# Piecewise loading and splitting of the first step, a longer PE warm-up, and a reordered last pair of steps

A Trainium2 kernel in raw Bass, reviewed for correctness before it was run.

## The reference

~~~python
import numpy as np
import jax
import jax.numpy as jnp
def _softmax(x, axis=-1):
    return jax.nn.softmax(x, axis=axis)
def _gelu(x):
    return jax.nn.gelu(x, approximate=True)
def _silu(x):
    return jax.nn.silu(x)
def _sigmoid(x):
    return jax.nn.sigmoid(x)
def _layernorm(x, axis=-1, eps=1e-05):
    m = jnp.mean(x, axis=axis, keepdims=True)
    v = jnp.var(x, axis=axis, keepdims=True)
    return (x - m) / jnp.sqrt(v + eps)
def _scatter_add(tgt, idx, src, axis=0):
    return tgt.at[idx].add(src)
def _segment_sum(src, seg, n):
    return jax.ops.segment_sum(src, seg, n)
kernel_name = 'mk_rec_standalone_d1_rec_r8_7edb0b'
def setup_inputs(seed: int=0):
    np.random.seed(seed)
    _w = jnp.asarray
    def _rec_inputs():
        import jax
        import jax.numpy as jnp
        _rk = jax.random.key(seed)
        r_x = -0.000520686 + 1.00062 * jax.random.normal(jax.random.fold_in(_rk, 1), (512, 2, 1024), jnp.float32)
        return r_x
    r_x = _rec_inputs()
    def _L0_rec_setup():
        import jax, jax.numpy as jnp
        import numpy as np
        B, L, D, F = (1024, 2, 1024, 4096)
        key = jax.random.key(seed)
        k1, k2, k3 = jax.random.split(key, 3)
        scale = 1.0 / np.sqrt(D)
        x = jax.random.normal(k1, (B, L, D), dtype=jnp.float32)
        W_enc = jax.random.normal(k2, (L, D, F), dtype=jnp.float32) * scale
        b_enc = jnp.zeros((F,), dtype=jnp.float32)
        W_dec = jax.random.normal(k3, (L, F, D), dtype=jnp.float32) * scale
        b_dec = jnp.zeros((L, D), dtype=jnp.float32)
        return {'x': x, 'W_enc': W_enc, 'b_enc': b_enc, 'W_dec': W_dec, 'b_dec': b_dec}
    _L0_rec_all = _L0_rec_setup()
    _L0_rec_in = {k: v for k, v in _L0_rec_all.items() if k in ('W_enc', 'b_enc', 'W_dec', 'b_dec')}
    del _L0_rec_all
    return {'r_x': r_x, 'L0_rec_W_enc': _L0_rec_in['W_enc'], 'L0_rec_b_enc': _L0_rec_in['b_enc'], 'L0_rec_W_dec': _L0_rec_in['W_dec'], 'L0_rec_b_dec': _L0_rec_in['b_dec']}
def reference(r_x, L0_rec_W_enc, L0_rec_b_enc, L0_rec_W_dec, L0_rec_b_dec):
    import jax
    import jax.numpy as jnp
    def _L0_rec_ref(x, W_enc, b_enc, W_dec, b_dec):
        import jax, jax.numpy as jnp
        import numpy as np
        B, L, D, F = (1024, 2, 1024, 4096)
        f = jax.nn.relu(jnp.einsum('bld,ldf->bf', x, W_enc) + b_enc)
        x_hat = jnp.einsum('bf,lfd->bld', f, W_dec) + b_dec
        return x_hat
    y = _L0_rec_ref(r_x, L0_rec_W_enc, L0_rec_b_enc, L0_rec_W_dec, L0_rec_b_dec)
    return y
_drawn_inputs = setup_inputs
def setup_inputs(seed=0):
    import zlib
    import numpy as np
    out = dict(_drawn_inputs(seed))
    spreads = {'L0_rec_b_enc': (0.0, 0.1), 'L0_rec_b_dec': (0.0, 0.1)}
    factors = {}
    for name, (base, spread) in spreads.items():
        noise = np.random.default_rng([zlib.crc32(name.encode()), seed]).standard_normal(out[name].shape)
        drawn = base * np.exp(spread * noise) if base else spread * noise
        out[name] = jnp.asarray(drawn.astype(out[name].dtype))
    for name, factor in factors.items():
        out[name] = (out[name] * factor).astype(out[name].dtype)
    return out
~~~

## The kernel before

This version passed the check below.

~~~python
from contextlib import ExitStack
import concourse.bass as bass
from concourse import mybir
def autoencoder_kernel(nc, xT, w_enc, b_enc, w_dec, b_dec, outT):
    F32 = mybir.dt.float32
    F32R = mybir.dt.float32r
    ACT = mybir.ActivationFunctionType
    ALU = mybir.AluOpType
    P = 128
    K, B = xT.shape
    LAYERS, F, D = w_dec.shape
    HB = B // 2
    C = 512
    PAIRS = 8
    RAW = 4
    WARM = 8
    assert LAYERS == 2 and K == 2 * PAIRS * P and B == 512 and D == 2 * C and F == 8 * C
    RUNS = [("enc1", True, 4, 0), ("enc2", False, 4, 0), ("dec1", False, 2, 0),
            ("dec2", True, 2, 0), ("dec3", True, 2, PAIRS), ("dec4", False, 2, PAIRS)]
    CHUNKS = [(r, kind, four, c, base) for r, (kind, four, n, base) in enumerate(RUNS) for c in range(n)]
    STEPS = len(CHUNKS) * PAIRS
    RUN_FIRST = [PAIRS * next(n for n, ch in enumerate(CHUNKS) if ch[0] == r) for r in range(len(RUNS))]
    RUN_LAST = [PAIRS * max(n for n, ch in enumerate(CHUNKS) if ch[0] == r) for r in range(len(RUNS))]
    FOUR = [CHUNKS[s // PAIRS][2] for s in range(STEPS)]
    BLOCKS = []
    for s in range(STEPS):
        before = BLOCKS[-1][1] if s else 0
        BLOCKS.append((before + 2, before + (4 if FOUR[s] else 3)))
    COPIES = {"enc1": 3, "enc2": 0, "dec1": 3, "dec2": 2, "dec3": 2, "dec4": 0}
    SUMS = {"enc1": 3, "enc2": 4, "dec1": 0, "dec2": 7, "dec3": 7, "dec4": 4}
    COPIED = [sum(COPIES[ch[1]] for ch in CHUNKS[:n]) for n in range(len(CHUNKS) + 1)]
    SUMMED = [sum(SUMS[ch[1]] for ch in CHUNKS[:n]) for n in range(len(CHUNKS) + 1)]
    FREES = {"enc1": [(True, 1), (True, 2), (True, 3), (False, 1)],
             "enc2": [(False, 2), (False, 3), (False, 4)],
             "dec4": [(False, 2), (False, 3), (False, 4)],
             "dec1": [(True, 1), (True, 2), (True, 3)],
             "dec2": [(True, 1), (True, 2), (False, 1), (False, 3)],
             "dec3": [(True, 1), (True, 2), (False, 1), (False, 3)]}
    def dve_sums_of(s):
        return 3 if FOUR[s] else 1
    W_SUMS = [0]
    for s in range(STEPS):
        W_SUMS.append(W_SUMS[-1] + dve_sums_of(s))
    TILE_STEP = [1, 2, 3, 4, 5, 5, 6, 6]
    TILED = [n for n, ch in enumerate(CHUNKS)
             if n and (CHUNKS[n - 1][1] == "enc2" or CHUNKS[n - 1][1] == "dec4")]
    def form_step(r, i):
        return i - 1 if r == 0 else RUN_LAST[r - 1] + i + 2
    FORMS_AT = {}
    for r in range(len(RUNS)):
        for i in range(PAIRS):
            FORMS_AT.setdefault(form_step(r, i), []).append((r, i))
    w_enc = w_enc.rearrange("l d (h f) -> (l d) h f", h=2)
    w_dec = w_dec.rearrange("l f d -> f l d")
    x_pairs = xT.rearrange("(h i p) b -> p i h b", h=2, p=P)
    with ExitStack() as ctx:
        def sbuf(name, shape, dt=F32):
            return ctx.enter_context(nc.sbuf_tensor(name, shape, dt))
        def sem(name):
            return ctx.enter_context(nc.semaphore(name))
        place = sbuf("place", [P, 76, HB])
        forms = sbuf("forms", [P, PAIRS, 2, 4, HB], F32R)
        w_raw = sbuf("w_raw", [P, RAW, 4 * C])
        w_split = sbuf("w_split", [P, 2, 2, 2, 2 * C], F32R)
        s_sum = sbuf("s_sum", [P, 2, HB])
        ident = sbuf("ident", [P, P])
        zeros = sbuf("zeros", [P, C], mybir.dt.bfloat16)
        b_enc_sb = sbuf("b_enc_sb", [P, F // P])
        b_dec_sb = sbuf("b_dec_sb", [P, LAYERS * D // P])
        sums = ctx.enter_context(nc.psum_tensor("sums", [P, 8, C], F32))
        w_loaded = [sem(f"w_loaded{s}") for s in range(RAW)]
        x_loaded = [sem(f"x_loaded{i}") for i in range(PAIRS + 1)]
        bias_loaded = sem("bias_loaded")
        zeros_set = sem("zeros_set")
        ident_set = sem("ident_set")
        w_sums_done = sem("w_sums_done")
        hi_done = sem("hi_done")
        lo_done = sem("lo_done")
        form_begun = sem("form_begun")
        form_summed = sem("form_summed")
        form_hi = sem("form_hi")
        form_lo = sem("form_lo")
        multiplied = sem("multiplied")
        copied = sem("copied")
        summed = sem("summed")
        transposed = sem("transposed")
        tile_out = sem("tile_out")
        tail_out = [sem("tail_out_act"), sem("tail_out_dve")]
        stored = sem("stored")
        T_PLACE = 72
        X_PLACE = [56, 60, 64, 68, 0, 4, T_PLACE, 48]
        X_AGAIN = 0
        def pair_place(r, i):
            if r < 2:
                return (X_AGAIN if r == 1 and i == PAIRS - 1 else X_PLACE[i]), 2
            q = i + RUNS[r][3]
            return (q // 4) * 16 + (q % 4) * 2, 8
        def whole(block):
            return place[:, block:block + 4, :].rearrange("p (m h) b -> p m (h b)", m=2)
        def out_place(n):
            _, kind, _, c, _ = CHUNKS[n]
            if kind in ("enc1", "enc2"):
                a, b = 8 * (1 + 2 * c), 8 * (2 + 2 * c)
                return a, b, a + 4, b + 4
            if c == 0:
                return 64, (T_PLACE if kind == "dec1" else 16), 20, 68
            return 0, 8, 12, 4
        U2, U3 = 24, 28
        OUT_PLACE = 32
        TAIL_BANK = [6, 7, 0, 1, 2, 3, 4, 5]
        def w_pos(s, p, n=1):
            return w_raw[:, s % RAW, p * C:(p + n) * C]
        def split(s, q, part):
            n = 2 if q == 0 or FOUR[s] else 1
            return w_split[:, s % 2, q, part, 0:n * C]
        def banks(p):
            return sums[:, 2 * p:2 * p + 2, :]
        def form_counts(r, i):
            return r * PAIRS + i + 1
        block = ctx.enter_context(nc.Block())
        @block.sync
        def _(sp):
            def load_w(s):
                _, kind, four, c, base = CHUNKS[s // PAIRS]
                i = s % PAIRS + base
                cols = slice(c * C, (c + 1) * C)
                w, half = (w_enc, PAIRS) if kind in ("enc1", "enc2") else (w_dec, 2 * PAIRS)
                if s >= RAW:
                    sp.wait_ge(lo_done, 2 * (s - RAW + 1))
                top, low = i * P, (half + i) * P
                if four:
                    sp.dma_start(w_pos(s, 0, 2).rearrange("p (h f) -> p h f", h=2),
                                 w[top:top + P, :, cols]).then_inc(w_loaded[s % RAW], 16)
                    sp.dma_start(w_pos(s, 2, 2).rearrange("p (h f) -> p h f", h=2),
                                 w[low:low + P, :, cols]).then_inc(w_loaded[s % RAW], 16)
                else:
                    sp.dma_start(w_pos(s, 0), w[top:top + P, 1, cols]).then_inc(w_loaded[s % RAW], 16)
                    sp.dma_start(w_pos(s, 1, 2).rearrange("p (h f) -> p h f", h=2),
                                 w[low:low + P, :, cols]).then_inc(w_loaded[s % RAW], 16)
            def load_x(i, block, loaded):
                sp.dma_start(whole(block), x_pairs[:, i, :, :]).then_inc(loaded, 16)
            def store(e):
                for t in range(8):
                    if e == 0:
                        sp.wait_ge(tile_out, 32 + t + 1)
                    else:
                        sp.wait_ge(tail_out[t % 2], t // 2 + 1)
                    row = (t // 4) * D + e * C + (t % 4) * P
                    src = OUT_PLACE + e * 16 + 2 * t
                    sp.dma_start(outT[row:row + P, :], place[:, src:src + 2, :]).then_inc(stored, 16)
            for s in range(RAW):
                load_x(s, X_PLACE[s], x_loaded[s])
                load_w(s)
            sp.dma_start(b_enc_sb[:], b_enc).then_inc(bias_loaded, 16)
            sp.dma_start(b_dec_sb[:], b_dec).then_inc(bias_loaded, 16)
            for s in range(RAW, PAIRS):
                load_x(s, X_PLACE[s], x_loaded[s])
                load_w(s)
            again = form_step(1, 4) + RAW
            for s in range(PAIRS, STEPS):
                load_w(s)
                if s == again:
                    sp.wait_ge(form_lo, form_counts(1, 4))
                    load_x(PAIRS - 1, X_AGAIN, x_loaded[PAIRS])
            store(0)
            store(1)
            sp.wait_ge(stored, 16 * 16)
        @block.gpsimd
        def _(pool):
            nc.gpsimd.memset(ident[:], 0.0).then_inc(ident_set, 1)
            pool.wait_ge(ident_set, 1)
            nc.gpsimd.affine_select(out=ident[:], in_=ident[:], compare_op=ALU.not_equal, fill=1.0,
                                    base=0, pattern=[[-1, P]], channel_multiplier=1).then_inc(ident_set, 1)
        @block.scalar
        def _(act):
            def hi(s, q):
                act.wait_ge(w_loaded[s % RAW], 32 * (s // RAW + 1))
                act.wait_ge(w_sums_done, W_SUMS[s + 1])
                if s >= 2:
                    act.wait_ge(multiplied, BLOCKS[s - 2][q])
                n = 2 if q == 0 or FOUR[s] else 1
                nc.scalar.copy(split(s, q, 0), w_pos(s, 2 * q, n)).then_inc(hi_done, 1)
            def form_his(r, i):
                at, kh = pair_place(r, i)
                if r < 2:
                    act.wait_ge(x_loaded[PAIRS if r == 1 and i == PAIRS - 1 else i], 16)
                else:
                    act.wait_ge(tile_out, 16 if r < 4 else 32)
                if r > 0:
                    act.wait_ge(multiplied, BLOCKS[RUN_LAST[r - 1] + i][1])
                if RUNS[r][1]:
                    nc.scalar.copy(forms[:, i, 0, 0:3:2, :],
                                   place[:, at:at + kh + 2:kh + 1, :]).then_inc(form_hi, 1)
                    act.wait_ge(form_summed, form_counts(r, i))
                    nc.scalar.copy(forms[:, i, 0, 1:4:2, :], s_sum[:]).then_inc(form_hi, 1)
                else:
                    nc.scalar.copy(forms[:, i, 0, 1, :], place[:, at + kh, :]).then_inc(form_hi, 1)
                    act.wait_ge(form_summed, form_counts(r, i))
                    nc.scalar.copy(forms[:, i, 0, 0:3:2, :], s_sum[:]).then_inc(form_hi, 1)
            def copy_out(n, k):
                kind = CHUNKS[n][1]
                y11, y12, y21, y22 = out_place(n)
                if kind == "enc1":
                    dst, p = [(y11, 0), (y12, 1), (y21, 2)][k]
                    if n >= 2:
                        act.wait_ge(form_lo, form_counts(0, 7) if n == 2 else form_counts(1, 3))
                elif kind == "dec1":
                    dst, p = [(y22, 0), (y11, 1), (y12, 2)][k]
                    if n == 8:
                        act.wait_ge(transposed, 32)
                    else:
                        act.wait_ge(form_lo, form_counts(3, 3))
                else:
                    dst, p = [(U2, 0), (U3, 1)][k]
                    act.wait_ge(form_lo, form_counts(3, PAIRS - 1))
                    act.wait_ge(summed, SUMMED[n])
                act.wait_ge(multiplied, BLOCKS[n * PAIRS + PAIRS - 1][0] - 2 + p + 1)
                nc.scalar.copy(whole(dst), banks(p)).then_inc(copied, 1)
            def tile(t):
                c, j = t // 8, t % 8
                act.wait_ge(transposed, t + 1)
                src = sums[:, 6 + t % 2, :]
                if c < 4:
                    if t == 0:
                        act.wait_ge(bias_loaded, 32)
                        act.wait_ge(form_lo, form_counts(1, PAIRS - 1))
                    at = 16 * c + 2 * j
                    col = (j // 4) * (F // P // 2) + c * 4 + j % 4
                    nc.scalar.activation(place[:, at:at + 2, :], src, ACT.Relu,
                                         bias=b_enc_sb[:, col:col + 1]).then_inc(tile_out, 1)
                else:
                    if t == 32:
                        act.wait_ge(form_lo, form_counts(5, PAIRS - 1))
                    at = OUT_PLACE + 2 * j
                    col = (j // 4) * (D // P) + j % 4
                    nc.scalar.activation(place[:, at:at + 2, :], src, ACT.Identity,
                                         bias=b_dec_sb[:, col:col + 1]).then_inc(tile_out, 1)
            form_his(0, 0)
            for s in range(STEPS):
                n, k = s // PAIRS, s % PAIRS
                hi(s, 0)
                if n and k == 1 and COPIES[CHUNKS[n - 1][1]] > 2:
                    copy_out(n - 1, 2)
                hi(s, 1)
                if n and k == 0 and COPIES[CHUNKS[n - 1][1]] > 1:
                    copy_out(n - 1, 0)
                    copy_out(n - 1, 1)
                for r, i in FORMS_AT.get(s, ()):
                    form_his(r, i)
                for m in TILED:
                    for j in range(8):
                        if s == m * PAIRS + TILE_STEP[j] + 2:
                            tile(TILED.index(m) * 8 + j)
            for j in range(8):
                if TILE_STEP[j] + 2 >= PAIRS:
                    tile(32 + j)
            for j in range(0, 8, 2):
                act.wait_ge(transposed, 40 + j + 1)
                at = OUT_PLACE + 16 + 2 * j
                col = (j // 4) * (D // P) + 4 + j % 4
                nc.scalar.activation(place[:, at:at + 2, :], sums[:, TAIL_BANK[j], :], ACT.Identity,
                                     bias=b_dec_sb[:, col:col + 1]).then_inc(tail_out[0], 1)
        @block.vector
        def _(dve):
            def add(out, a, b, op=ALU.add):
                return nc.vector.tensor_tensor(out, a, b, op)
            def w_sums(s):
                first = W_SUMS[s]
                dve.wait_ge(w_loaded[s % RAW], 32 * (s // RAW + 1))
                dst, src = (1, 0) if FOUR[s] else (0, 2)
                add(w_pos(s, dst), w_pos(s, dst), w_pos(s, src)).then_inc(w_sums_done, 1)
                if not FOUR[s]:
                    return
                dve.wait_ge(w_sums_done, first + 1)
                add(w_pos(s, 3), w_pos(s, 3), w_pos(s, 1)).then_inc(w_sums_done, 1)
                dve.wait_ge(w_sums_done, first + 2)
                add(w_pos(s, 2), w_pos(s, 2), w_pos(s, 3)).then_inc(w_sums_done, 1)
            def lo(s, q):
                dve.wait_ge(hi_done, 2 * s + q + 1)
                n = 2 if q == 0 or FOUR[s] else 1
                add(split(s, q, 1), w_pos(s, 2 * q, n), split(s, q, 0).bitcast(F32),
                    ALU.subtract).then_inc(lo_done, 1)
            def form_sums(r, i):
                at, kh = pair_place(r, i)
                if r < 2:
                    dve.wait_ge(x_loaded[PAIRS if r == 1 and i == PAIRS - 1 else i], 16)
                else:
                    dve.wait_ge(tile_out, 16 if r < 4 else 32)
                if r or i:
                    dve.wait_ge(form_lo, form_counts(r, i) - 1)
                if RUNS[r][1]:
                    add(s_sum[:, 0, :], place[:, at + kh + 1, :], place[:, at + 1, :],
                        ALU.subtract).then_inc(form_begun, 1)
                    dve.wait_ge(form_begun, form_counts(r, i))
                    add(s_sum[:, 1, :], s_sum[:, 0, :], place[:, at, :]).then_inc(form_summed, 1)
                else:
                    add(s_sum[:], place[:, at:at + kh + 1:kh, :], place[:, at + 1:at + kh + 2:kh, :],
                        ALU.subtract).then_inc(form_begun, 1)
                    dve.wait_ge(form_begun, form_counts(r, i))
                    add(s_sum[:, 1, :], s_sum[:, 1, :], s_sum[:, 0, :],
                        ALU.subtract).then_inc(form_summed, 1)
            def form_lo_direct(r, i):
                at, kh = pair_place(r, i)
                dve.wait_ge(form_hi, 2 * form_counts(r, i) - 1)
                if RUNS[r][1]:
                    add(forms[:, i, 1, 0:3:2, :], place[:, at:at + kh + 2:kh + 1, :],
                        forms[:, i, 0, 0:3:2, :].bitcast(F32), ALU.subtract)
                else:
                    add(forms[:, i, 1, 1, :], place[:, at + kh, :],
                        forms[:, i, 0, 1, :].bitcast(F32), ALU.subtract)
            def form_lo_sums(r, i):
                dve.wait_ge(form_hi, 2 * form_counts(r, i))
                which = slice(1, 4, 2) if RUNS[r][1] else slice(0, 3, 2)
                dve.wait_ge(form_summed, form_counts(r, i))
                add(forms[:, i, 1, which, :], s_sum[:], forms[:, i, 0, which, :].bitcast(F32),
                    ALU.subtract).then_inc(form_lo, 1)
            def take_out(n, k):
                kind = CHUNKS[n][1]
                y11, y12, y21, y22 = (whole(at) for at in out_place(n))
                u2, u3 = whole(U2), whole(U3)
                ready = BLOCKS[n * PAIRS + PAIRS - 1][0] - 2
                before = SUMMED[n]
                sub = ALU.subtract
                if k == 1 and before:
                    dve.wait_ge(summed, before)
                if kind == "enc1":
                    dve.wait_ge(copied, COPIED[n] + k)
                    if k == 1:
                        dve.wait_ge(multiplied, ready + 4)
                        op = add(y22, banks(3), y11, sub)
                    elif k == 2:
                        dve.wait_ge(summed, before + 1)
                        op = add(y12, y22, y12, sub)
                    else:
                        op = add(y21, y21, y22, sub)
                elif kind in ("enc2", "dec4"):
                    dve.wait_ge(multiplied, ready + (1 if k <= 2 else k - 1))
                    if k == 1:
                        op = add(y22, y12 if kind == "enc2" else y22, banks(0), sub)
                    elif k == 2:
                        op = add(y21, y21, banks(0))
                    elif k == 3:
                        op = add(y11, y11, banks(1))
                    else:
                        op = add(y12, y12, banks(2))
                else:
                    first = kind == "dec2"
                    if k == 1:
                        dve.wait_ge(copied, COPIED[n])
                        dve.wait_ge(multiplied, ready + 3)
                        op = add(y21, y22 if first else y21, banks(2))
                    elif k == 2:
                        dve.wait_ge(copied, COPIED[n + 1])
                        op = add(y11, y11, u2)
                    elif k == 3:
                        dve.wait_ge(multiplied, ready + 4)
                        op = add(u2, banks(3), u2, sub)
                    elif k == 4:
                        dve.wait_ge(summed, before + 3)
                        op = add(u3, u2, u3, sub)
                    elif k == 5:
                        op = add(y21, y21, u2, sub)
                    elif k == 6:
                        dve.wait_ge(summed, before + 4)
                        op = add(y12, u3, whole(out_place(n - 2)[1]) if first else y12)
                    else:
                        op = add(y22, u3, y22, sub if first else ALU.add)
                op.then_inc(summed, 1)
            nc.vector.memset(zeros[:], 0.0).then_inc(zeros_set, 1)
            form_sums(0, 0)
            w_sums(0)
            form_lo_direct(0, 0)
            form_lo_sums(0, 0)
            for s in range(STEPS):
                n, k = s // PAIRS, s % PAIRS
                kind = CHUNKS[n - 1][1] if n else None
                if k == 1 and kind in ("enc2", "dec4"):
                    for m in range(1, 5):
                        take_out(n - 1, m)
                if k == 1 and kind in ("dec2", "dec3"):
                    take_out(n - 1, 1)
                for r, i in FORMS_AT.get(s, ()):
                    form_sums(r, i)
                if s + 1 < STEPS:
                    w_sums(s + 1)
                lo(s, 0)
                if k == 1 and kind in ("dec2", "dec3"):
                    take_out(n - 1, 2)
                    take_out(n - 1, 3)
                if k == 1 and kind == "enc1":
                    take_out(n - 1, 1)
                lo(s, 1)
                for r, i in FORMS_AT.get(s, ()):
                    form_lo_direct(r, i)
                    form_lo_sums(r, i)
                if k == 1 and kind == "enc1":
                    take_out(n - 1, 2)
                    take_out(n - 1, 3)
                if k in (2, 3) and kind in ("dec2", "dec3"):
                    take_out(n - 1, 2 * k)
                    take_out(n - 1, 2 * k + 1)
            for m in range(1, 5):
                take_out(len(CHUNKS) - 1, m)
            for j in range(1, 8, 2):
                dve.wait_ge(transposed, 40 + j + 1)
                at = OUT_PLACE + 16 + 2 * j
                col = (j // 4) * (D // P) + 4 + j % 4
                nc.vector.tensor_scalar(place[:, at:at + 2, :], sums[:, TAIL_BANK[j], :],
                                        b_dec_sb[:, col:col + 1], None, ALU.add).then_inc(tail_out[1], 1)
        @block.tensor
        def _(pe):
            def multiply(s):
                n, k = s // PAIRS, s % PAIRS
                r, kind, four, c, _ = CHUNKS[n]
                if c == 0:
                    pe.wait_ge(form_lo, form_counts(r, k))
                for p in range(4 if four else 3):
                    q = p // 2
                    if p % 2 == 0:
                        pe.wait_ge(hi_done, 2 * s + q + 1)
                        pe.wait_ge(lo_done, 2 * s + q + 1)
                    if k == 0 and n > 0:
                        old = FREES[CHUNKS[n - 1][1]]
                        if p < len(old):
                            copy, number = old[p]
                            if copy:
                                pe.wait_ge(copied, COPIED[n - 1] + number)
                            else:
                                pe.wait_ge(summed, SUMMED[n - 1] + number)
                        elif kind == "dec2":
                            pe.wait_ge(tile_out, 32)
                    cols = slice((p % 2) * C, (p % 2 + 1) * C)
                    w_hi, w_lo = split(s, q, 0)[:, cols], split(s, q, 1)[:, cols]
                    for m in range(2):
                        out = sums[:, 2 * p + m, :]
                        v_hi = forms[:, k, 0, p, m * P:(m + 1) * P]
                        v_lo = forms[:, k, 1, p, m * P:(m + 1) * P]
                        nc.tensor.matmul(out, v_hi, w_hi, start=k == 0, stop=False)
                        nc.tensor.matmul(out, v_lo, w_hi, start=False, stop=False)
                        last = nc.tensor.matmul(out, v_hi, w_lo, start=False, stop=k == PAIRS - 1)
                    last.then_inc(multiplied, 1)
            def transpose(n, j, bank):
                y11, y12, y21, y22 = out_place(n)
                top, low = (y11, y21) if j < 4 else (y12, y22)
                for b in range(4):
                    at = (top if b < 2 else low) + (b % 2) * 2 + (j % 4) // 2
                    src = place[:, at, (j % 2) * P:(j % 2 + 1) * P]
                    last = nc.tensor.transpose(sums[:, bank, b * P:(b + 1) * P], src, ident[:])
                last.then_inc(transposed, 1)
            pe.wait_ge(zeros_set, 1)
            for _ in range(WARM):
                nc.tensor.matmul(sums[:, 7, :], zeros[:, 0:P], zeros[:], start=True, stop=True)
            for s in range(STEPS):
                n, k = s // PAIRS, s % PAIRS
                multiply(s)
                if n in TILED:
                    for j in range(8):
                        if TILE_STEP[j] == k:
                            t = TILED.index(n) * 8 + j
                            if t == 0:
                                pe.wait_ge(ident_set, 2)
                            if j == 0:
                                pe.wait_ge(summed, SUMMED[n])
                            if t >= 2:
                                pe.wait_ge(tile_out, t - 1)
                            transpose(n - 1, j, 6 + t % 2)
            n = len(CHUNKS) - 1
            for j in range(8):
                pe.wait_ge(summed, SUMMED[n] + (3 if j < 4 else 4))
                if j < 2:
                    pe.wait_ge(tile_out, 38 + j + 1)
                transpose(n, j, TAIL_BANK[j])
def kernel(r_x, L0_rec_W_enc, L0_rec_b_enc, L0_rec_W_dec, L0_rec_b_dec):
    import numpy as np
    import concourse.bacc as bacc
    from concourse.bass_utils import run_bass_kernel_spmd
    x, w_enc, b_enc, w_dec, b_dec = (np.asarray(a) for a in (
        r_x, L0_rec_W_enc, L0_rec_b_enc, L0_rec_W_dec, L0_rec_b_dec))
    batch, layers, width = x.shape
    arrays = {
        "xT": np.ascontiguousarray(x.reshape(batch, layers * width).T),
        "w_enc": np.ascontiguousarray(w_enc),
        "b_enc": np.ascontiguousarray(b_enc.reshape(-1, 128).T),
        "w_dec": np.ascontiguousarray(w_dec),
        "b_dec": np.ascontiguousarray(b_dec.reshape(-1, 128).T),
    }
    nc = bacc.Bacc("TRN2", target_bir_lowering=False, num_devices=1)
    args = [nc.dram_tensor(name, a.shape, mybir.dt.from_np(a.dtype), kind="ExternalInput").ap()
            for name, a in arrays.items()]
    out = nc.dram_tensor("outT", (layers * width, batch), mybir.dt.float32, kind="ExternalOutput").ap()
    autoencoder_kernel(nc, *args, out)
    result = run_bass_kernel_spmd(nc, [arrays], core_ids=[0])
    outT = result.results[0]["outT"]
    return np.ascontiguousarray(outT.T).reshape(batch, layers, width)
~~~

## The change

The change shortens both ends of the kernel. At the start, the first x and W_enc tiles arrive in separate pieces with their own semaphores, so the PE can begin product 0 once one x block and one weight block are split into high and low parts, while the other sums are still being formed. At the end, the last two K-steps are interleaved by product. The first two PSUM pairs of the last chunk then complete earlier, and the vector adds and tail transposes overlap the remaining matmuls. Four more warm-up matmuls cover the wait for the first data.

~~~diff
--- before.py
+++ after.py
@@ -12,9 +12,9 @@
     HB = B // 2
     C = 512
     PAIRS = 8
     RAW = 4
-    WARM = 8
+    WARM = 12
     assert LAYERS == 2 and K == 2 * PAIRS * P and B == 512 and D == 2 * C and F == 8 * C
     RUNS = [("enc1", True, 4, 0), ("enc2", False, 4, 0), ("dec1", False, 2, 0),
             ("dec2", True, 2, 0), ("dec3", True, 2, PAIRS), ("dec4", False, 2, PAIRS)]
     CHUNKS = [(r, kind, four, c, base) for r, (kind, four, n, base) in enumerate(RUNS) for c in range(n)]
@@ -69,8 +69,11 @@
         b_dec_sb = sbuf("b_dec_sb", [P, LAYERS * D // P])
         sums = ctx.enter_context(nc.psum_tensor("sums", [P, 8, C], F32))
         w_loaded = [sem(f"w_loaded{s}") for s in range(RAW)]
         x_loaded = [sem(f"x_loaded{i}") for i in range(PAIRS + 1)]
+        piece_loaded = [sem(f"piece_loaded{i}") for i in range(3)]
+        begun_hi = sem("begun_hi")
+        begun_lo = sem("begun_lo")
         bias_loaded = sem("bias_loaded")
         zeros_set = sem("zeros_set")
         ident_set = sem("ident_set")
         w_sums_done = sem("w_sums_done")
@@ -147,9 +150,17 @@
                         sp.wait_ge(tail_out[t % 2], t // 2 + 1)
                     row = (t // 4) * D + e * C + (t % 4) * P
                     src = OUT_PLACE + e * 16 + 2 * t
                     sp.dma_start(outT[row:row + P, :], place[:, src:src + 2, :]).then_inc(stored, 16)
-            for s in range(RAW):
+            first_x, first_w = whole(X_PLACE[0]), slice(0, C)
+            sp.dma_start(first_x[:, 0, :], x_pairs[:, 0, 0, :]).then_inc(piece_loaded[0], 16)
+            sp.dma_start(w_pos(0, 0), w_enc[0:P, 0, first_w]).then_inc(piece_loaded[1], 16)
+            sp.dma_start(first_x[:, 1, :], x_pairs[:, 0, 1, :]).then_inc(x_loaded[0], 16)
+            sp.dma_start(w_pos(0, 1), w_enc[0:P, 1, first_w]).then_inc(piece_loaded[2], 16)
+            low = slice(PAIRS * P, (PAIRS + 1) * P)
+            sp.dma_start(w_pos(0, 3), w_enc[low, 1, first_w]).then_inc(w_loaded[0], 16)
+            sp.dma_start(w_pos(0, 2), w_enc[low, 0, first_w]).then_inc(w_loaded[0], 16)
+            for s in range(1, RAW):
                 load_x(s, X_PLACE[s], x_loaded[s])
                 load_w(s)
             sp.dma_start(b_enc_sb[:], b_enc).then_inc(bias_loaded, 16)
             sp.dma_start(b_dec_sb[:], b_dec).then_inc(bias_loaded, 16)
@@ -234,12 +245,23 @@
                     at = OUT_PLACE + 2 * j
                     col = (j // 4) * (D // P) + j % 4
                     nc.scalar.activation(place[:, at:at + 2, :], src, ACT.Identity,
                                          bias=b_dec_sb[:, col:col + 1]).then_inc(tile_out, 1)
-            form_his(0, 0)
+            at, kh = pair_place(0, 0)
+            act.wait_ge(piece_loaded[0], 16)
+            nc.scalar.copy(forms[:, 0, 0, 0, :], place[:, at, :]).then_inc(begun_hi, 1)
+            act.wait_ge(piece_loaded[1], 16)
+            nc.scalar.copy(split(0, 0, 0)[:, 0:C], w_pos(0, 0)).then_inc(begun_hi, 1)
+            act.wait_ge(x_loaded[0], 16)
+            nc.scalar.copy(forms[:, 0, 0, 2, :], place[:, at + kh + 1, :]).then_inc(form_hi, 1)
+            act.wait_ge(form_summed, 1)
+            nc.scalar.copy(forms[:, 0, 0, 1:4:2, :], s_sum[:]).then_inc(form_hi, 1)
+            act.wait_ge(w_sums_done, 1)
+            nc.scalar.copy(split(0, 0, 0)[:, C:2 * C], w_pos(0, 1)).then_inc(hi_done, 1)
             for s in range(STEPS):
                 n, k = s // PAIRS, s % PAIRS
-                hi(s, 0)
+                if s:
+                    hi(s, 0)
                 if n and k == 1 and COPIES[CHUNKS[n - 1][1]] > 2:
                     copy_out(n - 1, 2)
                 hi(s, 1)
                 if n and k == 0 and COPIES[CHUNKS[n - 1][1]] > 1:
@@ -333,9 +355,12 @@
                         op = add(y12, y22, y12, sub)
                     else:
                         op = add(y21, y21, y22, sub)
                 elif kind in ("enc2", "dec4"):
-                    dve.wait_ge(multiplied, ready + (1 if k <= 2 else k - 1))
+                    if n < len(CHUNKS) - 1:
+                        dve.wait_ge(multiplied, ready + (1 if k <= 2 else k - 1))
+                    else:
+                        dve.wait_ge(multiplied, BLOCKS[STEPS - 3][1] + 2 * (1 if k <= 2 else k - 1))
                     if k == 1:
                         op = add(y22, y12 if kind == "enc2" else y22, banks(0), sub)
                     elif k == 2:
                         op = add(y21, y21, banks(0))
@@ -366,12 +391,30 @@
                     else:
                         op = add(y22, u3, y22, sub if first else ALU.add)
                 op.then_inc(summed, 1)
             nc.vector.memset(zeros[:], 0.0).then_inc(zeros_set, 1)
+            at, kh = pair_place(0, 0)
+            dve.wait_ge(begun_hi, 1)
+            add(forms[:, 0, 1, 0, :], place[:, at, :], forms[:, 0, 0, 0, :].bitcast(F32),
+                ALU.subtract).then_inc(begun_lo, 1)
+            dve.wait_ge(begun_hi, 2)
+            add(split(0, 0, 1)[:, 0:C], w_pos(0, 0), split(0, 0, 0)[:, 0:C].bitcast(F32),
+                ALU.subtract).then_inc(begun_lo, 1)
             form_sums(0, 0)
-            w_sums(0)
-            form_lo_direct(0, 0)
+            dve.wait_ge(piece_loaded[2], 16)
+            add(w_pos(0, 1), w_pos(0, 1), w_pos(0, 0)).then_inc(w_sums_done, 1)
+            dve.wait_ge(form_hi, 1)
+            add(forms[:, 0, 1, 2, :], place[:, at + kh + 1, :], forms[:, 0, 0, 2, :].bitcast(F32),
+                ALU.subtract)
             form_lo_sums(0, 0)
+            dve.wait_ge(hi_done, 1)
+            add(split(0, 0, 1)[:, C:2 * C], w_pos(0, 1), split(0, 0, 0)[:, C:2 * C].bitcast(F32),
+                ALU.subtract).then_inc(lo_done, 1)
+            dve.wait_ge(w_loaded[0], 32)
+            dve.wait_ge(w_sums_done, 1)
+            add(w_pos(0, 3), w_pos(0, 3), w_pos(0, 1)).then_inc(w_sums_done, 1)
+            dve.wait_ge(w_sums_done, 2)
+            add(w_pos(0, 2), w_pos(0, 2), w_pos(0, 3)).then_inc(w_sums_done, 1)
             for s in range(STEPS):
                 n, k = s // PAIRS, s % PAIRS
                 kind = CHUNKS[n - 1][1] if n else None
                 if k == 1 and kind in ("enc2", "dec4"):
@@ -382,9 +425,10 @@
                 for r, i in FORMS_AT.get(s, ()):
                     form_sums(r, i)
                 if s + 1 < STEPS:
                     w_sums(s + 1)
-                lo(s, 0)
+                if s:
+                    lo(s, 0)
                 if k == 1 and kind in ("dec2", "dec3"):
                     take_out(n - 1, 2)
                     take_out(n - 1, 3)
                 if k == 1 and kind == "enc1":
@@ -408,16 +452,21 @@
                 nc.vector.tensor_scalar(place[:, at:at + 2, :], sums[:, TAIL_BANK[j], :],
                                         b_dec_sb[:, col:col + 1], None, ALU.add).then_inc(tail_out[1], 1)
         @block.tensor
         def _(pe):
-            def multiply(s):
+            def multiply(s, products):
                 n, k = s // PAIRS, s % PAIRS
                 r, kind, four, c, _ = CHUNKS[n]
-                if c == 0:
+                if c == 0 and s > 0:
                     pe.wait_ge(form_lo, form_counts(r, k))
-                for p in range(4 if four else 3):
+                for p in products:
                     q = p // 2
-                    if p % 2 == 0:
+                    if s == 0 and p == 0:
+                        pe.wait_ge(begun_lo, 2)
+                    elif s == 0 and p == 1:
+                        pe.wait_ge(form_lo, 1)
+                        pe.wait_ge(lo_done, 1)
+                    elif p % 2 == 0:
                         pe.wait_ge(hi_done, 2 * s + q + 1)
                         pe.wait_ge(lo_done, 2 * s + q + 1)
                     if k == 0 and n > 0:
                         old = FREES[CHUNKS[n - 1][1]]
@@ -451,9 +500,13 @@
             for _ in range(WARM):
                 nc.tensor.matmul(sums[:, 7, :], zeros[:, 0:P], zeros[:], start=True, stop=True)
             for s in range(STEPS):
                 n, k = s // PAIRS, s % PAIRS
-                multiply(s)
+                if s < STEPS - 2:
+                    multiply(s, range(4 if FOUR[s] else 3))
+                elif s == STEPS - 2:
+                    multiply(s, [0])
+                    multiply(s + 1, [0])
                 if n in TILED:
                     for j in range(8):
                         if TILE_STEP[j] == k:
                             t = TILED.index(n) * 8 + j
@@ -464,9 +517,14 @@
                             if t >= 2:
                                 pe.wait_ge(tile_out, t - 1)
                             transpose(n - 1, j, 6 + t % 2)
             n = len(CHUNKS) - 1
+            multiply(STEPS - 2, [1])
+            multiply(STEPS - 1, [1])
+            multiply(STEPS - 2, [2])
             for j in range(8):
+                if j == 4:
+                    multiply(STEPS - 1, [2])
                 pe.wait_ge(summed, SUMMED[n] + (3 if j < 4 else 4))
                 if j < 2:
                     pe.wait_ge(tile_out, 38 + j + 1)
                 transpose(n, j, TAIL_BANK[j])
~~~

## The check

The check is the build for the chip, then a run in the instruction-level simulator with its race detector on. The run must end, and the outputs must be finite and agree with the reference within bounds. The ways it can end:

A. it passes
B. a data race: two accesses to the same memory (SBUF, PSUM or DRAM) that nothing orders, a PSUM bank conflict among them
C. a semaphore race: a wait that different increments can meet, or an increment or clear that is not ordered with a wait and can change what the wait sees
D. deadlock or hang: instructions wait on each other for ever, whether the build finds the cycle, the simulator stops, or the run times out
E. NaN or inf turns up in an output or on the way
F. wrong values: finite, but they differ from the reference by more than the check allows
G. a read of memory that was never written or still holds another tile's data, or an access out of bounds
H. the build refuses the kernel: no space, an operand or instruction that the hardware rules do not allow, or a check of the builder such as low-precision accumulation
I. the chip stops the program with an error

## The review, before the run

**Tail order against `multiplied` (riskiest).** The last chunk is dec4, with three products per step. Let M = `BLOCKS[STEPS - 3][1]`, the count after step 125.
- The PE now issues 126p0 (M+1), 127p0 (M+2), 126p1 (M+3), 127p1 (M+4), 126p2 (M+5), 127p2 (M+6).
- `take_out(15, k)` waits for M+2, M+2, M+4 and M+6, and reads `banks(0)`, `banks(0)`, `banks(1)`, `banks(2)`. Each wait is met only after step 127's product for that pair.
- No other wait uses counts above M. `hi(127, q)` needs `BLOCKS[125][q]`, and the `copy_out` and `form_his` waits lie in earlier chunks.
- Within each bank, step 126 still precedes step 127, so `stop` falls on the last matmul.

**Split buffers.** Steps 126 and 127 use slots 0 and 1, and nothing refills either afterwards. Product 1 has no wait of its own, but product 0 of the same step already waited for that `q`. Product 2 waits for 254 and 256.

**Tail deadlock.**
- `multiply(127, [0])` needs `hi_done` and `lo_done` at 255. ACT and DVE reach these with PE progress only through step 125, plus transposes already issued.
- Transposes 38 and 39 need `tile_out` 37 and 38. Those are tiles 36 and 37, which ACT runs at s=127 after `hi(127, 1)`; their transposes were issued at s=125.
- Tail transposes j<4 need SUMMED+3, hence M+4, already issued. `if j == 4: multiply(STEPS - 1, [2])` comes before the wait for SUMMED+4.

**Tail PSUM banks.**
- DVE reads 0-1 while PE writes 2-3, then 2-3 while PE writes 4-5.
- j=0..3 use banks 6, 7, 0, 1 only after the third sum. Banks 6 and 7 also wait for `tile_out` 39 and 40.
- 127p2 accumulates in 4-5 after those transposes. The Trainium skill's PSUM page limits a start flag's clearing to its own bank, so the partial sums survive.
- j=6,7 reuse banks 4-5 only after the fourth sum.

**Tail SBUF.** j<4 reads blocks 0-3 and 12-15 and DVE writes y12 at 8-11, so they are disjoint.

**First product.** The PE waits `begun_lo >= 2`.
- DVE's first increment follows ACT's x copy, and its second follows ACT's weight copy. ACT had waited on `piece_loaded[0]` and `piece_loaded[1]`, so all four operands are ordered transitively.
- The concurrent ACT and DVE writes go to forms 1-3 and split columns C:2C, disjoint from what the PE reads.

**Products 1 to 3.** Product 1 waits `form_lo >= 1` and `lo_done >= 1`. The unsignalled low write of form 2 precedes the `form_lo` instruction on the same queue, as `form_lo_direct` already did. Product 2 waits for 2 and 2, which also covers product 3.

**First-step counts.** `form_hi` gets 2, `w_sums_done` 3, `hi_done` 1+1 and `lo_done` 1+1, exactly what later formulas expect. `FORMS_AT[-1]` is never visited, so pair (0,0) is not formed twice.

**First-step cycles.** ACT waits for `form_summed`, then `w_sums_done >= 1`. DVE produces both before waiting for `form_hi` 2 and `hi_done` 1. No cycle.

**Same-engine reads after writes.** `w_pos(0, 3)` waits `w_sums_done` 1 and `w_pos(0, 2)` waits 2. The second low subtraction is ordered through ACT's wait on `w_sums_done`.

**Raw slot reuse.** `load_w(4)` waits `lo_done >= 2`, after every ACT and DVE use of slot 0. All waits for `w_loaded[0]` at 32 also precede it.

**x halves.** `x_loaded[0]` is now raised only by the low half's DMA. Both readers gained the top half earlier, ACT directly and DVE through `begun_hi`, so run 1 is safe.

**Layout, space, numerics.** `first_x[:, 0, :]` is blocks 56-57, the top rows, and the low weights go to positions 2 and 3 as before. No SBUF is added and about 36 semaphores are used. The 12 warm-ups write bank 7, which product 3 restarts. Per-bank summation order is unchanged.

The place that deserves the least trust is the `multiplied` renumbering with the interleaved tail; the numbers close.

A 0.93, B 0.025, C 0.01, D 0.015, E 0.003, F 0.007, G 0.004, H 0.005, I 0.001

Forecast: A.

## The result

The version passed the check. It also gave the right result on a Trainium2 chip.

## An earlier try

An earlier version of this change deadlocked:

~~~text
DeadlockException: Deadlock detected!
simulate(): machine quiescent with 11 timeline(s) still parked — deadlock:
  core 0 I-1924: parked on SemWait { wait: SyncWait { sync_type: semaphore, id: 133, ant_name: Some("tile_out"), wait_mode: sem_ge_imm, wait_value: Some(16), wait_reg: None }, receive_overhead_ns: 7 }
  core 0 I-1926: parked on DeviceAcquire { device: Engine { engine: DVE, component: WAIT_STAGE }, role: OTHER, parts: DeviceParts { mask: 65535, mode: 0 } }
  core 0 I-1928: parked on DeviceAcquire { device: Engine { engine: DVE, component: WAIT_STAGE }, role: OTHER, parts: DeviceParts { mask: 65535, mode: 0 } }
  core 0 I-1930: parked on DeviceAcquire { device: Engine { engine: DVE, component: WAIT_STAGE }, role: OTHER, parts: DeviceParts { mask: 65535, mode: 0 } }
  core 0 I-1932: parked on DeviceAcquire { device: Engine { engine: DVE, component: WAIT_STAGE }, role: OTHER, parts: DeviceParts { mask: 65535, mode: 0 } }
  core 0 I-3603: parked on SemWait { wait: SyncWait { sync_type: semaphore, id: 128, ant_name: Some("form_lo"), wait_mode: sem_ge_imm, wait_value: Some(1), wait_reg: None }, receive_overhead_ns: 12 }
[cut]
~~~

From that version to this one:

~~~diff
--- before.py
+++ after.py
@@ -70,7 +70,7 @@
         sums = ctx.enter_context(nc.psum_tensor("sums", [P, 8, C], F32))
         w_loaded = [sem(f"w_loaded{s}") for s in range(RAW)]
         x_loaded = [sem(f"x_loaded{i}") for i in range(PAIRS + 1)]
-        piece_loaded = [sem(f"piece_loaded{i}") for i in range(4)]
+        piece_loaded = [sem(f"piece_loaded{i}") for i in range(3)]
         begun_hi = sem("begun_hi")
         begun_lo = sem("begun_lo")
         bias_loaded = sem("bias_loaded")
@@ -154,8 +154,8 @@
             first_x, first_w = whole(X_PLACE[0]), slice(0, C)
             sp.dma_start(first_x[:, 0, :], x_pairs[:, 0, 0, :]).then_inc(piece_loaded[0], 16)
             sp.dma_start(w_pos(0, 0), w_enc[0:P, 0, first_w]).then_inc(piece_loaded[1], 16)
-            sp.dma_start(first_x[:, 1, :], x_pairs[:, 0, 1, :]).then_inc(piece_loaded[2], 16)
-            sp.dma_start(w_pos(0, 1), w_enc[0:P, 1, first_w]).then_inc(piece_loaded[3], 16)
+            sp.dma_start(first_x[:, 1, :], x_pairs[:, 0, 1, :]).then_inc(x_loaded[0], 16)
+            sp.dma_start(w_pos(0, 1), w_enc[0:P, 1, first_w]).then_inc(piece_loaded[2], 16)
             low = slice(PAIRS * P, (PAIRS + 1) * P)
             sp.dma_start(w_pos(0, 3), w_enc[low, 1, first_w]).then_inc(w_loaded[0], 16)
             sp.dma_start(w_pos(0, 2), w_enc[low, 0, first_w]).then_inc(w_loaded[0], 16)
@@ -193,9 +193,7 @@
                 nc.scalar.copy(split(s, q, 0), w_pos(s, 2 * q, n)).then_inc(hi_done, 1)
             def form_his(r, i):
                 at, kh = pair_place(r, i)
-                if r == 1 and i == 0:
-                    act.wait_ge(form_summed, form_counts(1, 0))
-                elif r < 2:
+                if r < 2:
                     act.wait_ge(x_loaded[PAIRS if r == 1 and i == PAIRS - 1 else i], 16)
                 else:
                     act.wait_ge(tile_out, 16 if r < 4 else 32)
@@ -253,7 +251,7 @@
             nc.scalar.copy(forms[:, 0, 0, 0, :], place[:, at, :]).then_inc(begun_hi, 1)
             act.wait_ge(piece_loaded[1], 16)
             nc.scalar.copy(split(0, 0, 0)[:, 0:C], w_pos(0, 0)).then_inc(begun_hi, 1)
-            act.wait_ge(piece_loaded[2], 16)
+            act.wait_ge(x_loaded[0], 16)
             nc.scalar.copy(forms[:, 0, 0, 2, :], place[:, at + kh + 1, :]).then_inc(form_hi, 1)
             act.wait_ge(form_summed, 1)
             nc.scalar.copy(forms[:, 0, 0, 1:4:2, :], s_sum[:]).then_inc(form_hi, 1)
@@ -306,7 +304,7 @@
                     ALU.subtract).then_inc(lo_done, 1)
             def form_sums(r, i):
                 at, kh = pair_place(r, i)
-                if r < 2 and r + i > 0:
+                if r < 2:
                     dve.wait_ge(x_loaded[PAIRS if r == 1 and i == PAIRS - 1 else i], 16)
                 else:
                     dve.wait_ge(tile_out, 16 if r < 4 else 32)
@@ -401,9 +399,8 @@
             dve.wait_ge(begun_hi, 2)
             add(split(0, 0, 1)[:, 0:C], w_pos(0, 0), split(0, 0, 0)[:, 0:C].bitcast(F32),
                 ALU.subtract).then_inc(begun_lo, 1)
+            form_sums(0, 0)
             dve.wait_ge(piece_loaded[2], 16)
-            form_sums(0, 0)
-            dve.wait_ge(piece_loaded[3], 16)
             add(w_pos(0, 1), w_pos(0, 1), w_pos(0, 0)).then_inc(w_sums_done, 1)
             dve.wait_ge(form_hi, 1)
             add(forms[:, 0, 1, 2, :], place[:, at + kh + 1, :], forms[:, 0, 0, 2, :].bitcast(F32),
~~~

## Which parts matter

Each of these was run through the same check:

- the change without its part at lines 238 to 337 (from `form_his(0, 0)`) of the kernel before: deadlocked ("DeadlockException: Deadlock detected! / simulate(): machine quiescent with 24 timeline(s) still parked — deadlock: /   core 0 I-1916: parked on SemWait { wait: SyncWait { sync_type: semaphore, id: 116, ant_name: Some("begun_hi"), wait_mode: sem_ge_imm, wait_value: Some(1), wait_reg: None }, receive_overhead_ns: 7 }")
- the change without its part at lines 370 to 374 (from `form_sums(0, 0)`) of the kernel before: deadlocked ("DeadlockException: Deadlock detected! / simulate(): machine quiescent with 21 timeline(s) still parked — deadlock: /   core 0 I-1983: parked on SemWait { wait: SyncWait { sync_type: semaphore, id: 122, ant_name: Some("hi_done"), wait_mode: sem_ge_imm, wait_value: Some(5), wait_reg: None }, receive_overhead_ns: 7 }")

## Why

**The opening.** Three runs show how tightly its semaphores are coupled. Up to its first `hi_done` wait, and apart from waits on its own increments, DVE waits in this order:
- `begun_hi` 1 and `begun_hi` 2;
- `x_loaded[0]` 16, inside `form_sums(0, 0)`;
- `piece_loaded[2]`;
- `form_hi` 1 and `form_hi` 2;
- `hi_done` 1.

ACT makes both `begun_hi` increments and the first `form_hi` increment before `act.wait_ge(form_summed, 1)`. DVE supplies that count, and the first `w_sums_done`, before it waits for `form_hi`. So no cycle forms.

**The earlier try.** It broke this inside `form_sums`. Under `if r < 2 and r + i > 0:`, pair (0, 0) fell into the other branch and waited for `tile_out` 16.
- On DVE, that wait comes before `form_lo_sums(0, 0)`, which makes the first `form_lo` increment.
- On PE, `pe.wait_ge(form_lo, 1)` guards product 1 of step 0, ahead of every transpose.
- On ACT, `tile` raises `tile_out`, but every `tile` call stands after `act.wait_ge(form_summed, 1)`, and DVE raises `form_summed` later in the same blocked `form_sums`.

DVE therefore waited for ACT, while ACT and PE both waited for DVE. The tool shows the `tile_out` 16 and `form_lo` 1 waits. The ACT link comes from the code.

The present version restores `if r < 2:` and makes the low x piece raise `x_loaded[0]`. Both halves of that repair are needed. With the branch restored but the piece still on its own semaphore, nothing would raise `x_loaded[0]`, since the loop now starts at `range(1, RAW)` (not run).

**Parts left out.** Without the scalar part, ACT runs the old `form_his(0, 0)` and nothing raises `begun_hi`. The run stopped with a wait on `begun_hi` 1.

Without the vector part, nothing raises `begun_lo`, so by the code PE stops at `pe.wait_ge(begun_lo, 2)`. ACT's `hi(2, 0)` then lacks `multiplied` 2, and DVE's `lo(2, 0)` lacks `hi_done` 2·2+0+1 = 5. That last wait is the one printed.

**Top half of x.** `form_sums(0, 0)` also reads the top half, although `x_loaded[0]` is now raised only by the low half's DMA. DVE has already passed `begun_hi` 1, which ACT raised after `piece_loaded[0]`.

**The tail.** Let M be `BLOCKS[STEPS - 3][1]`. PE completes products in the order 126p0, 127p0, 126p1, 127p1, 126p2, 127p2, giving M+1 to M+6. DVE waits for M+2, M+2, M+4 and M+6, each met by step 127's product on the banks it reads.

The old formula would have waited for M+4, M+4, M+5 and M+6. Those counts are also late enough and are reached before PE needs the sums. The new numbers therefore let the first three adds start earlier, and by the code correctness does not require them (no run reached the new tail with the old counts). A wait of M+1 for the first add would read banks 0 and 1 too soon (not run).

The placement of `multiply(STEPS - 1, [2])` does matter. It comes before PE's wait for `SUMMED[n] + 4`, while the fourth add needs M+6. Placed after that wait, PE would wait for DVE and DVE for PE (not run).

**Banks.** Transposes with j < 4 use banks 6, 7, 0 and 1, and wait for the third sum. Banks 6 and 7 also wait for `tile_out` 39 and 40. No transpose touches banks 4 and 5 until j = 6, which follows the fourth sum.

**Not settled.** The run without lines 238 to 337 also left out the new `multiplied` counts at line 337, but it deadlocked in the opening and so says nothing about them. No run leaves out the reordered products or restores `WARM = 8`. The tail account rests on the code, the passed check and the right chip result. No timing is shown.

## On a chip

A simulator pass alone leaves open whether DVE's low write of form 2, which has no increment of its own, has landed when PE sees the later `form_lo` increment; the code relies on queue order there, as the kernel before did. The right result on the chip is consistent with that for the run made. Whether the shorter ends and four extra warm-up matmuls save time is shown by nothing here.

## The review in hindsight

The forecast was right. The deciding steps were the products numbered M+1 to M+6 against DVE's four waits, and the first-step check "DVE produces both before waiting for `form_hi` 2 and `hi_done` 1. No cycle."

That check has one thin place. It did not quote the wait inside `form_sums`, `if r < 2:` with `x_loaded[0]`, or name the DMA that now raises it. This is where the earlier try deadlocked, so a sound cycle check has to open the helper and read its branch for pair (0, 0). The review did discuss `x_loaded[0]`, but as a question of which half it covers, not of whether the wait can be met.

The ranking gave least trust to the `multiplied` renumbering with the interleaved tail. The new counts are the earliest that are late enough, so a smaller one for the first, third or fourth add would read a bank too soon; the old formula's counts would by the code have been late enough as well. The other delicate tail line is where `multiply(STEPS - 1, [2])` stands, and the review did check it. All the deadlocks shown came from the opening.

## What to carry to other kernels

When a first trip is peeled out of a loop and given its own semaphores, list each engine's waits and increments in code order, including those inside helpers that are still called. Check which branch a helper takes for the peeled indices and who now raises the semaphore it waits for; one extra condition sent pair (0, 0) to a count that only much later work could supply. Peeled code on two engines is one unit: with either engine's half left out, the run deadlocked.
